# A change to a kernel

A Trainium2 kernel in raw Bass. Each change is traced through the code before it is run; then its result is given, and at the end why.

## The inputs

From the reference program:

~~~python
kernel_name = 'mk_audio_tower_d1_tok_audfeat1024_r4_b6c59b'
~~~

The reference program's inputs, by name, type and shape:

~~~text
x: float32 [8, 750, 256]
L0_attn_bind_key: float32 [256]
L0_attn_unbind_key: float32 [256]
L0_attn_gate: float32 [1]
L0_attn_decay: float32 []
L0_ffn_integration_weight: float32 [256]
L0_ffn_mu: float32 [256]
L0_ffn_router_w1: float32 [256, 64]
L0_ffn_router_b1: float32 [64]
L0_ffn_router_w2: float32 [64, 8]
L0_ffn_router_b2: float32 [8]
L0_ffn_halt_w1: float32 [256, 64]
L0_ffn_halt_b1: float32 [64]
L0_ffn_halt_w2: float32 [64, 1]
L0_ffn_halt_b2: float32 [1]
L0_ffn_expert_w1: float32 [8, 512, 64]
L0_ffn_expert_b1: float32 [8, 64]
L0_ffn_expert_w2: float32 [8, 64, 768]
L0_ffn_expert_b2: float32 [8, 768]
L0_ffn_shared_w1: float32 [512, 64]
L0_ffn_shared_b1: float32 [64]
L0_ffn_shared_w2: float32 [64, 768]
L0_ffn_shared_b2: float32 [768]
L0_ffn_shared_weight: float32 []
L0_ffn_refine_w1: float32 [256, 512]
L0_ffn_refine_b1: float32 [512]
L0_ffn_refine_w2: float32 [512, 256]
L0_ffn_refine_b2: float32 [256]
~~~

## The kernel

This version passes the check below. Parts that the changes do not touch are left out, as marked.

~~~python
import concourse.bass as bass
from concourse import mybir
from contextlib import ExitStack
P = 128
BATCH, SEQ, D = 8, 750, 256
SEG, DIL = 256, 2
NS = -(-SEQ // SEG)
NT = BATCH * NS
TAIL = (SEQ - (NS - 1) * SEG + DIL - 1) // DIL
E, HID, REF = 8, 64, 512
KD = D // P
EC = E * HID // P
PC = EC - 1
ORDER = [1, 2, 3, 4, 5, 6, 0, 7]
REP, NREP = 36, 4
MR = (NREP - 1) * REP + E
BR = 3
NX = 2 * NS
LATE = NT - 3
LN_EPS = 1e-5
_KEPT = [[("ident", P)],
         [("part", 3), ("decay", 1), ("gate", 1), ("sw", 1), ("b1r", 1),
# ... lines 23 to 26 left out
_STAGED = [[("bind", KD * D), ("unbind", KD * D)],
# ... lines 28 to 32 left out
_ALL = sum(_KEPT + _STAGED, [])
def _columns(groups):
    return sum(n for group in groups for _, n in group)
def _offsets():
    at, out = 0, {}
    for name, n in _ALL:
        out[name] = (at, n)
        at += n
    return out
OFF = _offsets()
NKEPT, NSTAGED = _columns(_KEPT), _columns(_STAGED)
TAN, RB = BR * BR * D, BR * D
NWORK = NS * (TAN + RB) + 3 * BR * D + 2 * D
class Tile:
    def __init__(self, b, s, low=None):
        self.b, self.s = b, s
        self.n = b * NS + s
        self.low = self.n if low is None else low
        self.x, self.turn = self.n % NX, self.n // NX
    def at(self, k):
        q, s = divmod(self.s + k, NS)
        return Tile(self.b + q, s, self.low + k)
    def exists(self):
        return not isinstance(self.n, int) or 0 <= self.n < NT
    def newest(self):
        return self.n == NT - 1
def passed(eng, sem, tile, back=0, per=1, step=None):
    step = per if step is None else step
    if tile.low - back < 0:
        assert isinstance(tile.n, int)
        return
    eng.wait_ge(sem, (tile.n - back) * per + step)
PARTS = [slice(0, 2), slice(2, EC)]
ENDS = [slice(0, HID), slice(HID, P)]
def audio_layer(nc, x, turned_x, params, out):
    fp32, f32r, bf16 = mybir.dt.float32, mybir.dt.float32r, mybir.dt.bfloat16
    u32 = mybir.dt.uint32
    ALU, ACT, AX = mybir.AluOpType, mybir.ActivationFunctionType, mybir.AxisListType
    ctx = ExitStack()
    with ctx:
        def sb(name, shape, dt=fp32):
            return ctx.enter_context(nc.sbuf_tensor(name, shape, dt))
        def ps(name, cols):
            return ctx.enter_context(nc.psum_tensor(name, [P, cols], fp32))
        def sem(name):
            return ctx.enter_context(nc.semaphore(name))
        par = sb("par", [P, NKEPT])
        work = sb("work", [P, NWORK])
        def pv(name, rows=P):
            a, n = OFF[name]
            return par[0:rows, a:a + n]
        def staged(name, rows=P):
            a, n = OFF[name]
            return work[0:rows, a - NKEPT:a - NKEPT + n]
# ... lines 87 to 93 left out
        w1r = pv("w1r").rearrange("p (k c m) -> p k c m", k=KD, c=1)
# ... lines 95 to 97 left out
        SK = HID + 2
# ... lines 99 to 146 left out
        xfT = sb("xfT", [P, KD, P])
        xj = [sb(f"xj_{w}", [P, KD, 2, P], f32r) for w in ("hi", "lo")]
        rh = sb("rh", [HID, P])
        lg = sb("lg", [P, E])
# ... lines 151 to 176 left out
        both = sb("both", [P, 2, D])
        x2 = sb("x2", [P, D])
        x2T = sb("x2T", [P, KD, P])
        rg = sb("rg", [P, REF // P, P])
        rgp = [sb(f"rg_{w}", [P, REF // P, P], f32r) for w in ("hi", "lo")]
# ... lines 182 to 184 left out
        pb = ps("pb", 512)
        cd = ps("cd", 1024)
        pc, pd = cd[:, 0:512], cd[:, 512:1024]
        def refine_ps(o):
            return ctl[1][:, 512:1024] if o.low < LATE else pd
        def refined(o):
            return ctl[0][:, 3 * D:4 * D] if o.low < LATE else pa[:, 0:D]
# ... lines 192 to 217 left out
        def sides(n, f):
            return slice(0 if n else 1, 2 if f else 1)
        def pairs(tile, j, c):
            return mexp[tile.s][:, :, :].rearrange("p (c j) m -> p j c m", j=2)[:, j, c, :]
        def run(slot):
            for t in range(-3, NT + 3):
                slot(Tile(t // NS, t % NS))
        @block.sync
        def _(sp):
            def load(groups, i, dst, first, done, rows=P):
                a = _columns(groups[0:i])
                z = a + _columns(groups[i:i + 1])
                sp.dma_start(dst[0:rows, a:z], params[0:rows, first + a:first + z]).then_inc(done[i], 16)
            def staging(i, rows=P):
                load(_STAGED, i, work, NKEPT, stage_in, rows)
            def keeping(i):
                load(_KEPT, i, par, 0, par_in)
            def tile_in(tile):
                rows = TAIL if tile.s == NS - 1 else P
                src = x_pairs[bass.ds(tile.b * (SEQ // DIL) + tile.s * P, rows), 0:D]
                sp.dma_start(xa[tile.x][0:rows, :], src).then_inc(x_in[tile.x], 16)
            def turned_in(tile):
                sp.dma_start(xT[tile.s][:, :, :].rearrange("p k m -> p (k m)"),
                             turned_x[bass.ds(tile.n * P, P), :]).then_inc(xT_in[tile.s], 16)
# ... lines 242 to 259 left out
            def slot(t):
                z, o = t.at(4), t.at(-3)
                if z.exists() and z.low > 2:
                    passed(sp, att_ps, z, back=NX)
                    tile_in(z)
                    passed(sp, score_ps, z, back=NS)
                    turned_in(z)
                if o.exists():
                    passed(sp, y_v, o)
                    sp.dma_start(out[bass.ds(o.n * P, P), :], y[o.s][:, :]).then_inc(y_out[o.s], 16)
# ... lines 270 to 273 left out
        def _(pool):
            TT = nc.gpsimd.tensor_tensor
# ... lines 276 to 278 left out
            pool.wait_ge(par_in[1], 16)
            TT(ib[:, :], pv("iw"), pv("rb2"), ALU.mult).then_inc(set_pool, 1)
            pool.wait_ge(set_pool, 2)
            def mask_lo(tile, j, part, done, gl_v, read, back):
                passed(pool, gl_v, tile)
                passed(pool, read, tile, back=back, per=BR, step=j + 2)
                for i, c in enumerate([slice(0, 2), slice(2, PC)] if j == 0 else [slice(0, PC)]):
                    passed(pool, me_sb, tile, per=2, step=i + j + 1)
                    TT(hm[1][:, j, c, :], gl[:, c, part, :], pairs(tile, j, c), ALU.mult).then_inc(done, 1)
            def refine_lo(o):
                passed(pool, rgh_sb, o)
                passed(pool, rl2_ps, o, back=1)
                TT(rgp[1][:, :, :], rg[:, :, :], rgp[0][:, :, :].bitcast(fp32), ALU.subtract).then_inc(rgl_g, 1)
            def state_lo(tile, part, src, hi_sb, done, joint):
                passed(pool, hi_sb, tile)
                passed(pool, e_ps, joint, back=1, per=2)
                TT(xj[1][:, :, part, :], src[:, 0:KD, :], xj[0][:, :, part, :].bitcast(fp32),
                   ALU.subtract).then_inc(done, 1)
            def slot(t):
                e, f, n, m, o = t.at(2), t.at(1), t.at(-1), t.at(-2), t.at(-3)
                if f.exists():
                    passed(pool, xn_v, f)
                    passed(pool, mv2_v, f, back=1)
                    TT(hx[:, :], h[:, :], xn[:, :], ALU.add).then_inc(hx_g, 1)
                if t.exists():
                    for j in range(2):
                        mask_lo(t, j, 1, hl1_g, gl1_v, *((u2_ps, 2) if m.exists() else (u1_ps, 1)))
                if f.exists():
                    passed(pool, mv2_v, f)
                    TT(vpe2[:, :], mv2[:, 1:2], eps_t[:, :], ALU.add).then_inc(vpe2_g, 1)
                    passed(pool, vpe2_g, f)
                    TT(rs2[:, :], vpe2[:, :], mhalf_t[:, :], ALU.pow).then_inc(rs2_g, 1)
# ... lines 311 to 316 left out
                if f.exists():
                    passed(pool, mask_v, f)
                    passed(pool, y_v, f, back=NX)
                    TT(base[f.x][:, :], h2[:, :], xf[f.s][:, :], ALU.add).then_inc(bs_g, 1)
                    passed(pool, bs_g, f)
                    TT(base[f.x][:, :], base[f.x][:, :], ib[:, :], ALU.add).then_inc(base_g, 1)
                    passed(pool, x1_v, f, back=NS)
                    TT(u0[f.s][:, :], xf[f.s][:, :], pv("mu"), ALU.subtract).then_inc(u0_g, 1)
                if n.exists() and t.exists():
                    passed(pool, x1_v, n)
                    TT(vu[n.s][:, 1, :], x1[n.s][:, :], pv("mu"), ALU.subtract).then_inc(u1_g, 1)
                if n.exists():
                    after = (u1_ps, -1) if t.exists() else (u2_ps, 1)
                    for j in range(2):
                        mask_lo(n, j, 0, hl2_g, gl2_v, *after)
                if t.newest():
                    passed(pool, x1_v, t)
                    TT(vu[t.s][:, 1, :], x1[t.s][:, :], pv("mu"), ALU.subtract).then_inc(u1_g, 1)
                if o.exists() and not t.exists() and not o.newest():
                    refine_lo(o)
                if e.exists():
                    passed(pool, mv1_v, e)
                    TT(vpe1[:, :], mv1[:, 1:2], eps_t[:, :], ALU.add).then_inc(vpe1_g, 1)
                    passed(pool, vpe1_g, e)
                    TT(rs1[:, :], vpe1[:, :], mhalf_t[:, :], ALU.pow).then_inc(rs1_g, 1)
                if t.low == 0:
                    pool.wait_ge(stage_in[4], 16)
                    r2m = staged("r2").rearrange("p (c m) -> p c m", c=REF // P)
                    TT(r2m, r2m, pv("iw").unsqueeze(1).to_broadcast([P, REF // P, D]), ALU.mult).then_inc(set_pool, 1)
                    pool.wait_ge(set_pool, 3)
                    pool.wait_ge(set_act, 6)
# ... lines 348 to 351 left out
        def _(pe):
            mm = nc.tensor.matmul
            pe.wait_ge(par_in[0], 16)
            def bound_and_back(i):
                pe.wait_ge(stage_in[0], 16)
                for q in range(KD):
                    last = mm(pa[:, i * D:(i + 1) * D], bindm[:, q, i * P:(i + 1) * P], unbindm[:, q, :],
                              start=(q == 0), stop=(q == KD - 1))
                last.then_inc(set_pe, 1)
            def hidden(dst, rows, w, chunks, rhs, nk, done=None):
                for c in chunks:
                    for q in range(nk):
                        last = mm(dst[0:rows, c * P:(c + 1) * P], w[:, q, c, :], rhs[:, q, :],
                                  start=(q == 0), stop=(q == nk - 1))
                if done is not None:
                    last.then_inc(done, 1)
            def shared_control(dst, sab, done, ncols):
                for a in range(0, ncols, 512):
                    z = min(ncols, a + 512)
                    mm(dst[:, a:z], sab[:, 0, :], w2sa[:, a:z], start=True, stop=False)
                    last = mm(dst[:, a:z], sab[0:SK, 1, :], w2sb[:, a:z], start=False, stop=True)
                last.then_inc(done, 1)
            def spans(ncols):
                return [(a, min(ncols, a + 512)) for a in range(0, ncols, 512)]
            def expert_hi(dst, j, tile, hi_v, a, z):
                for c in range(PC):
                    if j == 0 and a == 0 and c == 2:
                        passed(pe, hi_v, tile, per=3, step=2)
                    for i in range(2):
                        mm(dst[:, a:z], hm[0][:, j, c, :], w2e[i][:, c, a:z], start=(c == 0 and i == 0), stop=False)
            def expert_end(dst, j, tile, end_v, ncols):
                passed(pe, end_v, tile, per=2, step=j + 1)
                for a, z in spans(ncols):
                    mm(dst[:, a:z], hm[0][:, j, PC, :], w2a[:, 1 + j, a:z], start=False, stop=False)
            def expert_lo(dst, j, tile, lo_g, end_sb, done, ncols):
                rows = MR if j == 0 else P
                passed(pe, lo_g, tile, per=3, step=2 * j + 1)
                for a, z in spans(ncols):
                    for c in range(PC):
                        if j == 0 and a == 0 and c == 2:
                            passed(pe, lo_g, tile, per=3, step=2)
                        mm(dst[:, a:z], hm[1][:, j, c, :], w2e[0][:, c, a:z], start=False, stop=False)
                passed(pe, end_sb, tile, per=2, step=j + 1)
                for a, z in spans(ncols):
                    last = mm(dst[:, a:z], end[tile.s][0:rows, j, :], w2b[0:rows, 1 + j, a:z], start=False, stop=True)
                last.then_inc(done, 1)
            def expert_control(dst, j, tile, hi_v, end_v, lo_g, end_sb, done, ncols):
                for a, z in spans(ncols):
                    expert_hi(dst, j, tile, hi_v, a, z)
                expert_end(dst, j, tile, end_v, ncols)
                expert_lo(dst, j, tile, lo_g, end_sb, done, ncols)
            def turned(n):
                for q in range(2 * KD):
                    src = (x1[n.s] if q < KD else vu[n.s][:, 0, :])[:, (q % KD) * P:(q % KD + 1) * P]
                    last = nc.tensor.transpose(pc[:, q * P:(q + 1) * P], src, ident)
                last.then_inc(x1T_ps, 1)
            def second_turned(m):
                passed(pe, x2_v, m)
                for q in range(KD):
                    last = nc.tensor.transpose(pc[:, q * P:(q + 1) * P], x2[:, q * P:(q + 1) * P], ident)
                last.then_inc(x2T_ps, 1)
            def refine_in(o):
                passed(pe, x2T_sb, o)
                if o.low < LATE:
                    passed(pe, u2_sb, o.at(1), per=BR)
                else:
                    passed(pe, me_sb, Tile(BATCH - 1, NS - 1), per=2)
                passed(pe, rg_sb, o, back=1)
                hidden(refine_ps(o), P, r1, range(REF // P), x2T, KD, rl1_ps)
            def refine_hi(o):
                if o.low == 0:
                    pe.wait_ge(set_pool, 4)
                passed(pe, rgh_sb, o)
                passed(pe, y_v, o, back=1)
                if o.low >= LATE:
                    passed(pe, e_sb, Tile(BATCH - 1, NS - 1).at(2), per=2)
                halves = [range(0, 2), range(2, REF // P)] if o.newest() else [range(REF // P)]
                for i, half in enumerate(halves):
                    if i:
                        passed(pe, rgh_sb, o, step=2)
                    for w in range(2):
                        for c in half:
                            mm(refined(o), rgp[0][:, c, :], r2[w][:, c, :], start=(w == 0 and c == 0), stop=False)
            def refine_lo(o):
                passed(pe, rgl_g, o)
                for c in range(REF // P):
                    if o.newest() and c == 2:
                        passed(pe, rgl_g, o, step=2)
                    last = mm(refined(o), rgp[1][:, c, :], r2[0][:, c, :], start=False, stop=(c == REF // P - 1))
                last.then_inc(rl2_ps, 1)
            def first_layer(dst, wx, w, chunks, n, f, joint, width):
                x = sides(n, f)
# ... lines 444 to 463 left out
            def joint_shared(n, f, joint):
                if n and f:
                    passed(pe, x1h_sb, joint.at(-2))
                    passed(pe, xfh_sb, joint)
                elif n:
                    passed(pe, x1T_sb, joint.at(-2))
                first_layer(pb, w1s_x, w1s, range(1), n, f, joint, 512).then_inc(s_ps, 1)
            def joint_experts(n, f, joint):
                passed(pe, e_sb, joint, back=1, per=2)
                first_layer(pa, w1e_x, w1e, range(EC // 2), n, f, joint, 2 * P).then_inc(e_ps, 1)
                first_layer(pc, w1e_x, w1e, range(EC // 2, EC), n, f, joint, 2 * P).then_inc(e_ps, 1)
            def halted(sh, col, done):
                mm(pb[:, 2 * P + col:2 * P + col + 1], sh[:, :], pv("w2h"), start=True, stop=True).then_inc(done, 1)
            def exponentials_turned(e, f):
                if e.exists():
                    passed(pe, ex_sb, e)
                    if f.exists():
                        passed(pe, e_sb, f, per=2)
                    nc.tensor.transpose(pc[:, 0:P], ex[:, :], ident).then_inc(eT_ps, 1)
            def slot(t):
# ... lines 484 to 513 left out
                if f.exists():
# ... lines 515 to 520 left out
                    for q in range(KD):
                        last = mm(pd[:, 0:D], holo[f.s][:, q, :], mix[:, q, :], start=(q == 0), stop=(q == KD - 1))
                    last.then_inc(retr_ps, 1)
                if o.exists() and t.exists():
                    if f.exists():
                        passed(pe, scan_v, f)
                    else:
                        passed(pe, me_sb, t, per=2)
                    second_turned(o)
                if t.exists():
                    expert_end(ctl[1], 0, t, en1_v, 2 * D)
                    expert_lo(ctl[1], 0, t, hl1_g, eb1_sb, u1_ps, 2 * D)
                if o.exists() and t.exists():
                    refine_in(o)
                if t.exists():
                    passed(pe, hm1_v, t, per=3)
                    passed(pe, u1_sb, t, per=BR, step=1)
                    if t.low == 0:
                        pe.wait_ge(set_dve, 3)
                    expert_hi(ctl[0], 1, t, hm1_v, 0, 2 * D)
                if f.exists():
                    passed(pe, xf_v, f)
                    for q in range(KD):
                        last = nc.tensor.transpose(pd[:, q * P:(q + 1) * P], xf[f.s][:, q * P:(q + 1) * P], ident)
                    last.then_inc(xfT_ps, 1)
                if t.exists():
                    expert_end(ctl[0], 1, t, en1_v, 2 * D)
                    expert_lo(ctl[0], 1, t, hl1_g, eb1_sb, u1_ps, 2 * D)
                if f.exists():
                    passed(pe, xfT_sb, f)
                    passed(pe, xfh_sb, f)
                    if f.low == 0:
                        pe.wait_ge(par_in[1], 16)
                    hidden(pd, HID, w1r, range(1), xfT, KD, rh_ps)
                if n.exists() and t.exists():
                    passed(pe, x1_v, n)
                    if o.exists():
                        passed(pe, x2T_sb, o)
                    elif f.exists():
                        passed(pe, scan_v, f)
                    turned(n)
                if f.exists():
                    passed(pe, rh_sb, f)
                    mm(pd[:, 0:E], rh[:, :], pv("w2r", HID), start=True, stop=True).then_inc(lg_ps, 1)
                if o.exists() and not last_in:
                    refine_hi(o)
                    refine_lo(o)
                if f.exists() or n.exists() and t.exists():
                    if f.low == 0:
                        pe.wait_ge(par_in[2], 16)
                    if f.low == 1:
                        pe.wait_ge(set_dve, 4)
                    if t.exists():
                        passed(pe, th1_sb, t)
                    if m.exists():
                        passed(pe, th2_sb, m)
                    joint_shared(n.exists(), f.exists(), f)
                    joint_experts(n.exists(), f.exists(), f)
                if z.exists():
                    pe.wait_ge(xT_in[z.s], 16 * (z.b + 1))
                    if f.exists():
                        passed(pe, mask_v, f)
                    else:
                        passed(pe, smax_v, z, back=1)
                    for q in range(KD):
                        last = mm(pd[:, 0:P], xT[z.s][:, q, :], xT[z.s][:, q, :], start=(q == 0), stop=(q == KD - 1))
                    last.then_inc(score_ps, 1)
                if n.exists():
                    passed(pe, sl2_v, n)
                    if t.exists():
                        passed(pe, u1_sb, t, per=BR, step=2)
                        passed(pe, rg_sb, n, back=2)
                    else:
                        passed(pe, u2_sb, n, back=1, per=BR)
                    shared_control(ctl[1], sab2, u2_ps, 3 * D)
                    if not f.exists():
                        halted(sh2, 0, halt2_ps)
                if n.exists():
# ... lines 599 to 613 left out
                if e.exists():
# ... lines 615 to 619 left out
                    pe.wait_ge(x_in[e.x], 16 * (e.turn + 1))
                    mm(pd[:, 0:D], eT[:, :], xa[e.x][:, :], start=True, stop=True).then_inc(att_ps, 1)
                    if e.low == 0:
                        bound_and_back(0)
# ... lines 624 to 677 left out
                if m.exists() and not t.exists():
                    passed(pe, x2T_sb, m, back=1)
                    second_turned(m)
                if m.exists() and not f.exists():
                    refine_in(m)
            run(slot)
        @block.scalar
        def _(act):
            AF = nc.scalar.activation
            def rates():
                act.wait_ge(par_in[1], 16)
                AF(dcol, pv("decay"), ACT.Exp, scale=-1.0)
                AF(swc, pv("sw"), ACT.Exp, scale=-1.0).then_inc(set_act, 1)
            def constants():
                AF(identb[:, :], ident, ACT.Copy)
                act.wait_ge(stage_in[1], 16)
                AF(expandb[:, :, :].rearrange("p c m -> p (c m)"), staged("expand", E), ACT.Copy)
                act.wait_ge(stage_in[2], 16)
                AF(w2b[:, :, :].rearrange("p c m -> p (c m)"), staged("w2b"), ACT.Copy).then_inc(set_act, 1)
            def first_weight():
                act.wait_ge(par_in[2], 16)
                AF(w1s_x[0][:, :, :, :], w1s[:, 0:KD, :, :], ACT.Copy)
                AF(w1e_x[0][:, :, :, :], w1e[:, 0:KD, :, :], ACT.Copy).then_inc(set_act, 1)
            def routed_weight():
                act.wait_ge(stage_in[5], 16)
                AF(w2e[0][:, :, :].rearrange("p c m -> p (c m)"), staged("w2e"), ACT.Copy).then_inc(set_act, 1)
            def refine_units(o):
                passed(act, rl1_ps, o)
                passed(act, rgl_g, o, back=1)
                for c in range(REF // P):
                    a = OFF["rb1"][0] + c
                    last = AF(rg[:, c, :], refine_ps(o)[:, c * P:(c + 1) * P], ACT.Gelu, bias=par[:, a:a + 1])
                    if o.newest() and c % 2:
                        last.then_inc(rg_sb, 1)
                        passed(act, rg_sb, o, step=1 + c // 2)
                        passed(act, rl2_ps, o, back=1)
                        AF(rgp[0][:, c - 1:c + 1, :], rg[:, c - 1:c + 1, :], ACT.Copy).then_inc(rgh_sb, 1)
                if not o.newest():
                    last.then_inc(rg_sb, 1)
                    passed(act, rg_sb, o)
                    passed(act, rl2_ps, o, back=1)
                    AF(rgp[0][:, :, :], rg[:, :, :], ACT.Copy).then_inc(rgh_sb, 1)
            def softplus_of(m, t):
                nc.scalar.preload_act_table_set("softplus")
                if m.exists():
                    passed(act, u2_sb, m, per=BR)
                    AF(rb[m.s][:, :, :], rb[m.s][:, :, :], ACT.Softplus).then_inc(sp2_sb, 1)
                if t.exists():
                    passed(act, u1_sb, t, per=BR)
                    passed(act, x1_v, t, back=1)
                    AF(pq[:, :, 0, :], rb[t.s][:, :, :], ACT.Softplus).then_inc(sp1_sb, 1)
            def table_of_gelus():
                nc.scalar.preload_act_table_set("gelu_and_others")
            def state(dst, src, cols, tile, ps_sem, done):
                passed(act, ps_sem, tile)
                AF(dst[:, :, :].rearrange("p k m -> p (k m)"), src[:, 0:cols], ACT.Copy).then_inc(done, 1)
            def state_hi(part, src, tile, done, joint):
                passed(act, e_ps, joint, back=1, per=2)
                AF(xj[0][:, :, part, :], src[:, 0:D].rearrange("p (k m) -> p k m", k=KD), ACT.Copy).then_inc(done, 1)
            def shared_units(tile, part, s_sb, sh, sab, halt_ps, sl_v, joint):
                passed(act, s_ps, joint)
                passed(act, halt_ps, tile, back=1)
                passed(act, sl_v, tile, back=1)
                s = slice(part * P, (part + 1) * P)
                AF(sh[:, :], pb[:, s], ACT.Gelu, bias=pv("b1s"))
                AF(sab[0:HID, :, :], pb[0:HID, s].unsqueeze(1).to_broadcast([HID, 2, P]), ACT.Gelu,
                   bias=pv("b1s", HID)).then_inc(s_sb, 1)
            def expert_units(n, f, joint):
                x = sides(n, f)
                for c in range(EC):
                    passed(act, e_ps, joint, per=2, step=c // 2 + 1)
                    a = OFF["b1e"][0] + c
                    src = (pa, pc)[c // 2][:, (c % 2) * 2 * P:(c % 2 + 1) * 2 * P].rearrange("p (h m) -> p h m", h=2)
                    last = AF(ge[:, c, x, :], src[:, x, :], ACT.Gelu, bias=par[:, a:a + 1])
                    if c % 2:
                        last.then_inc(e_sb, 1)
            def hi_part(tile, part, joint, gh_sb, gl_v):
                passed(act, e_sb, joint, per=2)
                passed(act, gl_v, tile, back=1)
                AF(gh[:, :, part, :], ge[:, :, part, :], ACT.Copy).then_inc(gh_sb, 1)
            def end_hi(tile, j, hi_v, done):
                passed(act, hi_v, tile, per=3, step=2 + j)
                r = ENDS[j]
                AF(end[tile.s][r, j, :], hm[0][r, j, PC, :].bitcast(fp32), ACT.Copy).then_inc(done, 1)
            def unit(tile, j, done, ps_sem, ctl_t, kinds):
                passed(act, ps_sem, tile, per=BR, step=j + 1)
                AF(tan[tile.s][:, 1:kinds, j, :],
                   ctl_t[:, D:kinds * D].rearrange("p (a d) -> p a d", a=kinds - 1), ACT.Tanh, scale=0.5)
                AF(rb[tile.s][:, j, :], ctl_t[:, 0:D], ACT.Copy).then_inc(done, 1)
            def gates(m):
                passed(act, u2_sb, m, per=BR)
                passed(act, tw_sb, m)
                passed(act, w3_v, m)
                passed(act, prod_v, m, back=1)
                for j in range(BR):
                    w = w3[m.s][:, j:j + 1]
                    last = AF(gw[:, j, :], tan[m.s][:, 1, j, :], ACT.Identity, scale=w, bias=w)
                last.then_inc(gate_sb, 1)
            def halts(tile, col, th, halt_ps, done):
                passed(act, halt_ps, tile)
                AF(th[:, tile.s:tile.s + 1], pb[:, 2 * P + col:2 * P + col + 1], ACT.Tanh, scale=0.5,
                   bias=hb2h).then_inc(done, 1)
            def softmaxed(e):
                nc.scalar.preload_act_table_set("exp_and_others")
                passed(act, smax_v, e)
                passed(act, eT_ps, e, back=1)
                AF(ex[:, :], sc[:, :], ACT.Exp, scale=-1.0, bias=nmx[:, e.s:e.s + 1],
                   accum_out=esum[:, e.s:e.s + 1]).then_inc(ex_sb, 1)
            def slot(t):
                z, e, f, n, m, o = t.at(3), t.at(2), t.at(1), t.at(-1), t.at(-2), t.at(-3)
                last_in = n.exists() and not t.exists()
                if f.exists() and f.low == 0:
                    table_of_gelus()
                    constants()
                if t.exists():
                    if t.low == 0:
                        act.wait_ge(set_dve, 3)
                    if t.low == 2:
                        act.wait_ge(set_pool, 4)
                    passed(act, sums_v, t, back=NS)
                    unit(t, 0, u1_sb, u1_ps, ctl[0], 2)
                    if m.exists():
                        gates(m)
                if o.exists() and t.exists():
                    passed(act, rl1_ps, o, back=1)
                    state(x2T, pc, D, o, x2T_ps, x2T_sb)
                if t.exists():
                    end_hi(t, 0, hm1_v, eb1_sb)
                    halts(t, 1, th1, halt1_ps, th1_sb)
                    if m.exists() and not n.newest():
                        halts(m, 0, th2, halt2_ps, th2_sb)
                    end_hi(t, 1, hm1_v, eb1_sb)
                    unit(t, 1, u1_sb, u1_ps, ctl[1], 2)
                if t.exists() and e.exists():
                    table_of_gelus()
                if o.exists():
                    if m.exists() and not n.exists():
                        softplus_of(m, t)
                        passed(act, rl1_ps, o, back=1)
                        state(x2T, pc, D, o, x2T_ps, x2T_sb)
                        table_of_gelus()
                    refine_units(o)
                if f.exists():
                    passed(act, e_ps, f, back=1, per=2)
                    passed(act, rh_ps, f, back=1)
                    passed(act, xfl_g, f, back=1)
                    state(xfT, pd, D, f, xfT_ps, xfT_sb)
                    state_hi(1, pd, f, xfh_sb, f)
                    passed(act, rh_ps, f)
                    AF(rh[:, :], pd[0:HID, 0:P], ACT.Gelu, bias=pv("b1r", HID)).then_inc(rh_sb, 1)
                    if f.low == 0:
                        routed_weight()
                if t.exists():
                    unit(t, 2, u1_sb, u1_ps, ctl[0], 2)
                if n.exists() and t.exists():
                    passed(act, e_ps, f, back=1, per=2)
                    passed(act, x1l_g, n, back=1)
                    state(x1T, pc, 2 * D, n, x1T_ps, x1T_sb)
                    if f.exists():
                        state_hi(0, pc, n, x1h_sb, f)
                if t.exists():
                    softplus_of(m, t)
                    table_of_gelus()
                if n.exists() and t.exists():
                    shared_units(n, 0, s2_sb, sh2, sab2, halt2_ps, sl2_v, f)
                elif f.exists():
                    shared_units(f, 1, s1_sb, sh1, sab1, halt1_ps, sl1_v, f)
                if f.exists() or n.exists() and t.exists():
                    if t.exists():
                        passed(act, hm1_v, t, per=3)
                        passed(act, gl1_v, t)
                    if m.exists():
                        passed(act, gl2_v, m)
                    expert_units(n.exists(), f.exists(), f)
                if n.exists() and t.exists():
                    hi_part(n, 0, f, gh2_sb, gl2_v)
                if e.exists():
                    passed(act, eT_ps, e)
                    passed(act, att_ps, e, back=1)
                    AF(eT[:, :], pc[:, 0:P], ACT.Copy).then_inc(eT_sb, 1)
                if n.exists():
                    passed(act, pq1_v, n)
                    unit(n, 0, u2_sb, u2_ps, ctl[1], 3)
                if f.exists() and n.exists():
                    shared_units(f, 1, s1_sb, sh1, sab1, halt1_ps, sl1_v, f)
                if n.exists():
                    end_hi(n, 0, hm2_v, eb2_sb)
                    if not f.exists():
                        halts(n, 0, th2, halt2_ps, th2_sb)
                    if t.newest():
# ... lines 868 to 872 left out
                if e.exists():
                    passed(act, att_ps, e)
                    passed(act, rinv_v, e)
                    passed(act, hx_g, e, back=1)
                    AF(h[:, :], pd[:, 0:D], ACT.Copy, scale=rinv[:, :]).then_inc(h_sb, 1)
                if f.exists():
                    passed(act, mT_ps, f)
                    passed(act, u2_ps, f, back=NS, per=BR)
                    AF(end[f.s][0:MR, :, :], pc[0:MR, 0:2 * P].rearrange("p (j m) -> p j m", j=2), ACT.Copy)
                    AF(maskT[:, :, :].rearrange("p j m -> p (j m)"), pc[0:E, 0:2 * P], ACT.Copy).then_inc(mT_sb, 1)
                if f.exists():
                    hi_part(f, 1, f, gh1_sb, gl1_v)
# ... lines 885 to 898 left out
                if f.exists():
                    passed(act, en2_v, f, back=NS, per=2)
                    passed(act, hl2_g, f, back=NS, per=3)
                    for i, (lo, hi) in enumerate(((0, 4), (4, 8))):
                        passed(act, me_ps, f, per=2, step=i + 1)
                        AF(mexp[f.s][:, lo:hi, :].rearrange("p c m -> p (c m)"), cd[:, lo * P:hi * P],
                           ACT.Copy).then_inc(me_sb, 1)
                    if f.low == 0:
                        act.wait_ge(stage_in[3], 16)
                        AF(w2a[:, :, :].rearrange("p c m -> p (c m)"), staged("w2a"), ACT.Copy).then_inc(set_act, 1)
                        first_weight()
                if t.newest() or m.exists() and not n.exists():
# ... lines 911 to 914 left out
                if t.low == 0:
                    act.wait_ge(set_pool, 3)
                    AF(r2[0][:, :, :].rearrange("p c m -> p (c m)"), staged("r2"), ACT.Copy).then_inc(set_act, 1)
            run(slot)
        @block.vector
        def _(dve):
            V = nc.vector
            links = [0]
            def link(ins):
                links[0] += 1
                ins.then_inc(dve_link, 1)
                dve.wait_ge(dve_link, links[0])
# ... lines 927 to 937 left out
            def rates():
                dve.wait_ge(par_in[1], 16)
                dve.wait_ge(set_act, 1)
                link(V.tensor_scalar(dcol, dcol, 1.0, None, ALU.add))
                link(V.reciprocal(dcol, dcol))
                link(V.tensor_scalar(decays[:, :], decays[:, :], dcol, None, ALU.mult))
            def branch_rates():
                link(V.tensor_scalar(swc, swc, 1.0, None, ALU.add))
                link(V.reciprocal(swc, swc))
                link(V.tensor_scalar(omsw, swc, -1.0, 1.0, ALU.mult, ALU.add))
                V.tensor_scalar(homsw, omsw, 0.5, None, ALU.mult)
                link(V.tensor_scalar(nomsw, omsw, -0.5, None, ALU.mult))
                for s in range(NS):
                    link(V.tensor_copy(w3[s][:, 0:1], swc))
                link(V.tensor_scalar(hb2h, pv("hb2"), 0.5, None, ALU.mult))
            part = [par[:, OFF["part"][0] + i:OFF["part"][0] + i + 1] for i in range(3)]
            def gated_mix():
                dve.wait_ge(set_pe, 2)
                V.tensor_scalar(mix[:, :, :].rearrange("p k m -> p (k m)"), pa[:, :], pv("gate"), None,
                                ALU.mult).then_inc(set_dve, 1)
            def shared_weight_low(ks):
                dve.wait_ge(set_act, 2)
                w2bm = staged("w2b").rearrange("p (k m) -> p k m", k=3)
                for k in ks:
                    last = V.scalar_tensor_tensor(w2b[:, k, :], w2b[:, k, :].bitcast(fp32), part[k], w2bm[:, k, :],
                                                  ALU.mult, ALU.add)
                return last
            def first_weight_low():
                dve.wait_ge(set_act, 5)
                V.tensor_tensor(w1s_x[1][:, :, :, :], w1s[:, 0:KD, :, :], w1s_x[0][:, :, :, :].bitcast(fp32), ALU.subtract)
                V.tensor_tensor(w1e_x[1][:, :, :, :], w1e[:, 0:KD, :, :], w1e_x[0][:, :, :, :].bitcast(fp32),
                                ALU.subtract).then_inc(set_dve, 1)
            def routed_weight_low():
                dve.wait_ge(set_act, 3)
                flat = [w[:, :, :].rearrange("p c m -> p (c m)") for w in w2e]
                V.tensor_tensor(flat[1], staged("w2e"), flat[0].bitcast(fp32), ALU.subtract).then_inc(set_dve, 1)
            def shared_lo(tile, s_sb, sh, sab, done):
                passed(dve, s_sb, tile)
                V.tensor_tensor(sab[HID:P, 0, :], sh[0:HID, :], sab[0:HID, 0, :].bitcast(fp32), ALU.subtract).then_inc(done, 1)
            def mask_hi(tile, j, part, joint, done, read, back):
                passed(dve, read, tile, back=back, per=BR, step=j + 2)
                for i, c in enumerate(PARTS if j == 0 else [slice(0, EC)]):
                    passed(dve, me_sb, tile, per=2, step=i + j + 1)
                    passed(dve, e_sb, joint, per=2, step=i + j + 1)
                    V.tensor_tensor(hm[0][:, j, c, :], ge[:, c, part, :], pairs(tile, j, c), ALU.mult).then_inc(done, 1)
            def end_lo(tile, j, part, gl_v, hi_v, done):
                passed(dve, gl_v, tile)
                passed(dve, hi_v, tile, per=3, step=2 + j)
                r = ENDS[j]
                V.tensor_tensor(hm[0][ENDS[1 - j], j, PC, :], gl[r, PC, part, :], mexp[tile.s][r, 2 * PC + j, :],
                                ALU.mult).then_inc(done, 1)
            def part_lo(tile, part, gh_sb, gl_v, read):
                passed(dve, gh_sb, tile)
                passed(dve, read, tile, back=1, per=3)
                V.tensor_tensor(gl[:, :, part, :], ge[:, :, part, :], gh[:, :, part, :].bitcast(fp32),
                                ALU.subtract).then_inc(gl_v, 1)
            def last_refine_lo(o):
                passed(dve, rl2_ps, o, back=1)
                for i in range(2):
                    passed(dve, rgh_sb, o, step=1 + i)
                    c = slice(2 * i, 2 * i + 2)
                    V.tensor_tensor(rgp[1][:, c, :], rg[:, c, :], rgp[0][:, c, :].bitcast(fp32),
                                    ALU.subtract).then_inc(rgl_g, 1)
            def output(o):
                passed(dve, rl2_ps, o)
                passed(dve, base_g, o)
                if o.b > 0:
                    dve.wait_ge(y_out[o.s], 16 * o.b)
                V.tensor_tensor(y[o.s][:, :], refined(o), base[o.x][:, :], ALU.add).then_inc(y_v, 1)
            def gated(t):
                passed(dve, sp1_sb, t)
                V.scalar_tensor_tensor(pq[:, :, 1, :], tan[t.s][:, 1, :, :], 1.0, pq[:, :, 0, :], ALU.add,
                                       ALU.mult).then_inc(pq1_v, 1)
            def weighted(t):
                passed(dve, pq1_v, t)
                link(V.tensor_scalar(acc[:, :, :], pq[:, 0, :, :], w3[t.s][:, 0:1], None, ALU.mult))
                for j in range(1, BR):
                    link(V.scalar_tensor_tensor(acc[:, :, :], pq[:, j, :, :], w3[t.s][:, j:j + 1], acc[:, :, :],
                                                ALU.mult, ALU.add))
            def moved(t):
                passed(dve, th1_sb, t)
                link(V.tensor_scalar(nh[:, :], th1[:, t.s:t.s + 1], -0.5, -0.5, ALU.mult, ALU.add))
                passed(dve, u0_g, t)
                link(V.scalar_tensor_tensor(vu[t.s][:, :, :], acc[:, :, :], nh[:, :],
                                            u0[t.s][:, :].unsqueeze(1).to_broadcast([P, 2, D]), ALU.mult, ALU.mult))
                V.scalar_tensor_tensor(x1[t.s][:, :], vu[t.s][:, 1, :], 0.05, xf[t.s][:, :], ALU.mult,
                                       ALU.add).then_inc(x1_v, 1)
            def gates(m):
                if m.low == 0:
                    dve.wait_ge(set_pool, 4)
                passed(dve, u2_sb, m, per=BR)
                if m.low < NT - 2:
                    passed(dve, gate_sb, m)
                    return
                for j in range(BR):
                    last = V.tensor_scalar(gw[:, j, :], tan[m.s][:, 1, j, :], 1.0, w3[m.s][:, j:j + 1], ALU.add, ALU.mult)
                link(last)
            def velocity_gates(m):
                V.scalar_tensor_tensor(tan[m.s][:, 0, :, :], tan[m.s][:, 2, :, :], 1.0, gw[:, :, :], ALU.add, ALU.mult)
            def products(m):
                passed(dve, sp2_sb, m)
                V.tensor_tensor(tan[m.s][:, 1, :, :], rb[m.s][:, :, :], gw[:, :, :], ALU.mult).then_inc(prod_v, 1)
                passed(dve, prod_v, m)
            def summed(m):
                link(V.tensor_tensor(both[:, :, :], tan[m.s][:, 0:2, 0, :], tan[m.s][:, 0:2, 1, :], ALU.add))
                V.tensor_tensor(both[:, :, :], both[:, :, :], tan[m.s][:, 0:2, 2, :], ALU.add).then_inc(sums_v, 1)
            def second_moved(m):
                passed(dve, u1_g, m)
                passed(dve, sums_v, m)
                link(V.tensor_tensor(both[:, :, :], both[:, :, :], vu[m.s][:, :, :], ALU.mult))
                passed(dve, th2_sb, m)
                V.tensor_scalar(h2c[:, :], th2[:, m.s:m.s + 1], 0.025, 0.025, ALU.mult, ALU.add)
                link(V.scalar_tensor_tensor(t1[:, :], both[:, 0, :], 0.5, both[:, 1, :], ALU.mult, ALU.subtract))
                passed(dve, x2T_ps, m, back=1)
                V.scalar_tensor_tensor(x2[:, :], t1[:, :], h2c[:, :], x1[m.s][:, :], ALU.mult,
                                       ALU.add).then_inc(x2_v, 1)
            def slot(t):
                z, e, f, n, m, o = t.at(3), t.at(2), t.at(1), t.at(-1), t.at(-2), t.at(-3)
                last_in = n.exists() and not t.exists()
                if f.exists():
                    passed(dve, xnT_ps, f)
                    for q in range(KD):
# ... lines 1060 to 1062 left out
                        last = V.tensor_tensor_scan(holo[f.s][:, q, :], decays[:, :], pc[:, q * P:(q + 1) * P], carry,
                                                    ALU.mult, ALU.add)
                    last.then_inc(scan_v, 1)
                    if f.low == 0:
# ... lines 1067 to 1069 left out
                    mask_hi(t, 1, 1, t, hm1_v, last_ps, back)
                    for j in range(2):
                        end_lo(t, j, 1, gl1_v, hm1_v, en1_v)
                if f.exists():
                    passed(dve, retr_ps, f)
                    passed(dve, hx_g, f)
                    passed(dve, base_g, f, back=1)
                    link(V.tensor_tensor(h2[:, :], pd[:, 0:D], hx[:, :], ALU.add))
                    link(V.bn_stats(st[:, :], h2[:, :]))
                    passed(dve, rs2_g, f, back=1)
                    V.bn_aggr(mv2[:, :], st[:, :]).then_inc(mv2_v, 1)
                if n.exists() and t.exists():
                    weighted(n)
                if f.exists():
                    passed(dve, rs2_g, f)
                    passed(dve, mv2_v, f)
                    V.tensor_scalar(xf[f.s][:, :], h2[:, :], mv2[:, 0:1], rs2[:, :], ALU.subtract,
                                    ALU.mult).then_inc(xf_v, 1)
                    if f.low == 0:
                        branch_rates()
                        shared_weight_low(range(1))
                    if f.low == 1:
                        first_weight_low()
                if n.exists() and t.exists():
                    moved(n)
                if m.exists() and not last_in:
                    gates(m)
                    velocity_gates(m)
                if f.exists():
                    passed(dve, lg_ps, f)
                    link(V.tensor_tensor(lg[:, :], pd[:, 0:E], pv("b2r"), ALU.add))
                    link(V.max(top[:, :], lg[:, :]))
                    second = top[:, 1:2]
                    V.tensor_scalar(over[:, :], lg[:, :], second, None, ALU.is_gt)
                    V.tensor_scalar(tied[:, :], lg[:, :], second, None, ALU.is_equal)
                    link(V.tensor_scalar(need[:, :], top[:, 0:1], second, 1.0, ALU.is_equal, ALU.add))
                    link(V.tensor_tensor_scan(count[:, :], ones[:, 0:E], tied[:, :], 0.0, ALU.mult, ALU.add))
                    link(V.scalar_tensor_tensor(chosen[:, :], count[:, :], need[:, :], tied[:, :], ALU.is_le, ALU.mult))
                    link(V.tensor_tensor(chosen[:, :], chosen[:, :], over[:, :], ALU.add))
                    link(V.tensor_tensor_scan(place[:, :], ones[:, 0:E], chosen[:, :], 0.0, ALU.mult, ALU.add))
                    passed(dve, mT_ps, f, back=1)
                    copies = [P, NREP, E]
                    for j in range(2):
                        last = V.scalar_tensor_tensor(
                            mask[:, j, :].rearrange("p (r m) -> p r m", r=NREP)[:, :, 0:E],
                            place[:, :].unsqueeze(1).to_broadcast(copies), float(j + 1),
                            chosen[:, :].unsqueeze(1).to_broadcast(copies), ALU.is_equal, ALU.mult)
                    last.then_inc(mask_v, 1)
                    link(V.scalar_tensor_tensor(side[:, :], place[:, :], 1.5, chosen[:, :], ALU.subtract, ALU.mult))
                    passed(dve, tw_sb, f, back=1)
                    V.scalar_tensor_tensor(side[:, :], lg[:, :], -2.0, side[:, :], ALU.mult, ALU.mult,
                                           accum_out=dif[:, :]).then_inc(dif_v, 1)
                    if f.low == 0:
                        shared_weight_low(range(1, 2))
                if o.exists() and t.exists():
                    output(o)
                if m.exists() and not last_in and not t.newest():
                    products(m)
                    summed(m)
                if t.newest():
                    gated(t)
                    weighted(t)
                if n.exists() and t.exists():
                    shared_lo(n, s2_sb, sh2, sab2, sl2_v)
                    mask_hi(n, 0, 0, f, hm2_v, u1_ps, -1)
                if t.newest():
                    moved(t)
                if z.exists():
# ... lines 1138 to 1158 left out
                if f.exists():
# ... lines 1160 to 1164 left out
                    V.tensor_scalar(w3[f.s][:, 1:2], tw[:, :], homsw, homsw, ALU.mult, ALU.add)
                    V.tensor_scalar(w3[f.s][:, 2:3], tw[:, :], nomsw, homsw, ALU.mult, ALU.add).then_inc(w3_v, 1)
                    passed(dve, w3_v, f)
                if e.exists():
# ... lines 1169 to 1201 left out
def _pack(i):
# ... lines 1203 to 1235 left out
    twice = lambda w: np.tile(w, (P // HID, 1))
# ... lines 1237 to 1253 left out
def _turned(x):
    import numpy as np
    rows = np.zeros((BATCH, NS * P, D), np.float32)
    rows[:, 0:SEQ // DIL] = x[:, ::DIL]
    tiles = rows.reshape(NT, P, KD, P).transpose(0, 3, 2, 1)
    return np.ascontiguousarray(tiles).reshape(NT * P, KD * P)
def kernel(**inputs):
# ... lines 1261 to 1268 left out
    args = [nc.dram_tensor(n, a.shape, _mybir.dt.from_np(a.dtype), kind="ExternalInput").ap()
            for n, a in arrays.items()]
    out = nc.dram_tensor("out_dram", (NT * P, D), _mybir.dt.float32, kind="ExternalOutput").ap()
# ... lines 1272 to 1275 left out
~~~

## The check

Each version is built for the chip and then run in the instruction-level simulator with its race detector on. The run must end, and the outputs must be finite and agree with the reference within bounds. A version can fail by a data race, a semaphore race, a deadlock, NaN or inf, wrong values, a read of memory that it has not written, or a refusal by the build. The simulator fills memory that was never written with NaN and refuses most reads of bytes that still belong to an earlier tile. The race detector takes semaphore waits and drains, with what follows from them, as order. Queue order serves between TensorE's matmuls and transposes, except in the row-tile case below; on another engine it does not order a compute instruction's write after an earlier compute instruction's read, whatever the distance. It also counts as data races, when nothing orders them, two engines on one PSUM bank and 32-partition quadrant, reads included; two matmuls from different row tiles of one tiling mode into one bank and quadrant; and two Pool instructions in which different Q7 cores both read or both write the same 16 partitions, the cores being counted from each operand's start partition. A wait on an engine's compute instruction covers its earlier compute instructions. Most reads of SBUF or PSUM bytes last written under another tensor's name are refused, padding included.

## Change 1, to the kernel above

~~~diff
--- before.py
+++ after.py
@@ -548,10 +548,9 @@
                     expert_lo(ctl[0], 1, t, hl1_g, eb1_sb, u1_ps, 2 * D)
                 if f.exists():
                     passed(pe, xfT_sb, f)
-                    passed(pe, xfh_sb, f)
                     if f.low == 0:
                         pe.wait_ge(par_in[1], 16)
-                    hidden(pd, HID, w1r, range(1), xfT, KD, rh_ps)
+                    hidden(pd[:, D:D + P], HID, w1r, range(1), xfT, KD, rh_ps)
                 if n.exists() and t.exists():
                     passed(pe, x1_v, n)
                     if o.exists():
@@ -561,7 +560,7 @@
                     turned(n)
                 if f.exists():
                     passed(pe, rh_sb, f)
-                    mm(pd[:, 0:E], rh[:, :], pv("w2r", HID), start=True, stop=True).then_inc(lg_ps, 1)
+                    mm(pd[:, D + P:D + P + E], rh[:, :], pv("w2r", HID), start=True, stop=True).then_inc(lg_ps, 1)
                 if o.exists() and not last_in:
                     refine_hi(o)
                     refine_lo(o)
@@ -714,9 +713,10 @@
                         AF(rgp[0][:, c - 1:c + 1, :], rg[:, c - 1:c + 1, :], ACT.Copy).then_inc(rgh_sb, 1)
                 if not o.newest():
                     last.then_inc(rg_sb, 1)
-                    passed(act, rg_sb, o)
-                    passed(act, rl2_ps, o, back=1)
-                    AF(rgp[0][:, :, :], rg[:, :, :], ACT.Copy).then_inc(rgh_sb, 1)
+            def refine_rounded(o):
+                passed(act, rg_sb, o)
+                passed(act, rl2_ps, o, back=1)
+                AF(rgp[0][:, :, :], rg[:, :, :], ACT.Copy).then_inc(rgh_sb, 1)
             def softplus_of(m, t):
                 nc.scalar.preload_act_table_set("softplus")
                 if m.exists():
@@ -817,14 +817,18 @@
                         state(x2T, pc, D, o, x2T_ps, x2T_sb)
                         table_of_gelus()
                     refine_units(o)
+                    if not f.exists() and not o.newest():
+                        refine_rounded(o)
                 if f.exists():
                     passed(act, e_ps, f, back=1, per=2)
                     passed(act, rh_ps, f, back=1)
                     passed(act, xfl_g, f, back=1)
                     state(xfT, pd, D, f, xfT_ps, xfT_sb)
+                    if o.exists():
+                        refine_rounded(o)
                     state_hi(1, pd, f, xfh_sb, f)
                     passed(act, rh_ps, f)
-                    AF(rh[:, :], pd[0:HID, 0:P], ACT.Gelu, bias=pv("b1r", HID)).then_inc(rh_sb, 1)
+                    AF(rh[:, :], pd[0:HID, D:D + P], ACT.Gelu, bias=pv("b1r", HID)).then_inc(rh_sb, 1)
                     if f.low == 0:
                         routed_weight()
                 if t.exists():
@@ -1097,7 +1101,7 @@
                     velocity_gates(m)
                 if f.exists():
                     passed(dve, lg_ps, f)
-                    link(V.tensor_tensor(lg[:, :], pd[:, 0:E], pv("b2r"), ALU.add))
+                    link(V.tensor_tensor(lg[:, :], pd[:, D + P:D + P + E], pv("b2r"), ALU.add))
                     link(V.max(top[:, :], lg[:, :]))
                     second = top[:, 1:2]
                     V.tensor_scalar(over[:, :], lg[:, :], second, None, ALU.is_gt)
~~~

### Trace

1. The hunks, in the diff's order.
 - PE, `f` block: `passed(pe, xfh_sb, f)` is removed. The router's hidden product moves from `pd[0:64, 0:128]` to `pd[0:64, 256:384]`.
 - PE, router logits: `pd[:, 0:E]` becomes `pd[:, D + P:D + P + E]`, columns 384 to 391.
 - ACT, `refine_units`: the rounding copy into `rgp[0]` for a tile that is not the newest, with its waits on `rg_sb` and `rl2_ps` and its increment of `rgh_sb`, moves into `refine_rounded`.
 - ACT, `slot`: `refine_rounded(o)` runs at once where `f` does not exist and `o` is not the newest. Otherwise it runs between `state(xfT, ...)` and `state_hi(1, pd, ...)`.
 - ACT: the `rh` Gelu reads `pd[0:HID, D:D + P]`.
 - DVE: the `lg` add reads `pd[:, D + P:D + P + E]`.

2. Sizes. D = 256, P = 128, E = 8, HID = 64, NS = 3, NT = 24, LATE = 21. `cd` has 1024 fp32 columns, two banks of 2 KiB per partition, and `pd = cd[:, 512:1024]` is the second of them. Columns 384 to 391 lie inside its 512. `pd[:, D:D + P]` passed as `dst` is then cut by `dst[0:rows, c * P:(c + 1) * P]` with c = 0 and rows = 64, so its shape is [64, 128]. The output starts at partition 0, its addresses are 4-byte aligned and it stays inside one bank. The new operands are legal.

3. Are the moved bytes written before they are read? The `rh` Gelu waits with `passed(act, rh_ps, f)`, and `rh_ps` comes from the last matmul of `hidden` into columns 256 to 383. The `lg` add waits `passed(dve, lg_ps, f)`, which the logit matmul into 384 to 391 increments. Writer and reader use the same columns in both cases, so values and initialisation hold.

4. Who else uses the `pd` bank around `hidden`? PE writes `pd[:, q * P:(q + 1) * P]` for q = 0, 1, columns 0 to 255 on 128 partitions, and increments `xfT_ps`. ACT then reads these columns twice: `state(xfT, pd, D, f, xfT_ps, xfT_sb)` and `state_hi(1, pd, f, xfh_sb, f)`, whose source is `src[:, 0:D]`. Each read increments its own semaphore. The old product overwrote columns 0 to 127 and waited for both reads. The new product touches other columns and waits only `passed(pe, xfT_sb, f)`.

5. Does disjointness of columns suffice? The Trainium skill's PSUM page says that a TensorE write and a ScalarE read in one bank and 32-partition quadrant collide even at disjoint columns, and that the guard belongs on bank × quadrant. `hidden` writes partitions 0 to 63, quadrants 0 and 1. `state_hi` reads partitions 0 to 127, all four quadrants. They share the `pd` bank in quadrants 0 and 1. An order between them is therefore needed.

6. Does another wait supply that order? Take the first trip, t = -1, f = 0.
 - PE: the `xfT_ps` transposes; the `t` block is skipped, since t does not exist; then `passed(pe, xfT_sb, f)` with value 1, `pe.wait_ge(par_in[1], 16)`, then `hidden`.
 - ACT: `state` raises `xfT_sb` to 1; `o` does not exist, so no `refine_rounded`; `state_hi` follows and raises `xfh_sb` to 1; then the wait on `rh_ps`.
 `par_in[1]` is a DMA semaphore with no tie to `state_hi`. A wait on `xfT_sb` covers `state` and what ACT did before it, while `state_hi` comes after it. In the other direction, `state_hi` waits only `e_ps` with back = 1, which is skipped at f = 0, and not `rh_ps` of this tile. Neither instruction precedes the other by any semaphore. PE is released at the completion of `state`, just when ACT turns to `state_hi`, so overlap is also likely in time.

7. A middle trip, t = 10, f = 11, o = 7. ACT runs `state`, then `refine_rounded(7)`, then `state_hi`. The rounding copy delays `state_hi` further past `xfT_sb`, so PE's `hidden` for tile 11 may run under the copy or under `state_hi`. PE's `expert_lo(ctl[0], 1, ...)` comes before the wait and involves only ACT work preceding `state_hi`: the `end` copies. The order is still absent. On the last trip with f, t = 22, f = 23, the same pair stands.

8. Are the later accesses to the bank ordered? The logit matmul waits `passed(pe, rh_sb, f)`, and the `rh` Gelu comes after `state_hi` on ACT, so that wait covers both. The `lg` add on DVE waits `lg_ps`; PE's next write to `pd`, the scores, waits `passed(pe, mask_v, f)`, which lies behind the add. This part closes. `start=True` clears the bank's written bits in the quadrants written, but no accumulation is open in `pd` then: the transposes are finished, and the product ended with its own stop.

9. Could the moved rounding deadlock? With f present and o present (t = 3 to 22), `refine_rounded` now stands behind `xfT_ps` of f. PE issues those transposes after `refine_in(o)` and before `refine_hi(o)`, whose `rgh_sb` wait is the only printed PE wait on the copy. The transposes need `xf_v`, which needs `rs2_g` from Pool, computed in its printed code before the left-out stretch where a refine_lo could wait for `rgh_sb`. `rl2_ps` with back = 1 came in the previous slot. `hidden` no longer waits for `state_hi`. The printed lines show no cycle.

10. Is the copy made exactly once per tile? o = 0 to 19 go through the `f` block (t = 3 to 22). o = 20, 21, 22 (t = 23 to 25) take `if not f.exists() and not o.newest()`. o = 23 (t = 26) uses the halves inside `refine_units`. The counts of `rgh_sb` match. `rg` is not rewritten before the copy: the next `refine_units` comes later on ACT and waits `rgl_g`, which depends on the copy. `refine_ps(o)` is `pd` only for o ≥ 21, when f is gone, so it never meets the `f` block.

11. Weighing. The moved columns, the logits and the moved copy hold on the printed lines. The removed wait leaves PE's write of `pd[0:64, 256:384]` and ACT's read of `pd[:, 0:256]` unordered in one bank and two shared quadrants, from f = 0 on every schedule. The check counts that as a data race. No earlier failure was found; wrong values or a hang have no printed cause. The expectation is a reported PSUM bank conflict between `hidden` and `state_hi`.

Verdict before the run: it fails with a data race (chance of passing: 4 in 100).

### Result

The version failed with a data race.

~~~text
PsumBankConflict: PSUM bank conflict (core 0): PE WRITE(cd) and the earlier Activation READ(cd) both use PSUM bank 7, partitions 0-31, and nothing orders them: the earlier instruction is Activation instruction #11 and engine PE is only synchronized with Activation instructions through #10.
Prior Instruction I-6868 : ACT Activation out=[dt.float32r@xj_hi_set+128:[[512, 128], [256, 2], [1, 128]]] in=[dt.float32@cd_set+512:[[1024, 128], [1, 256]], 0, 1, 0] func=ActivationFunctionType.Copy  update:S[xfh_sb]++1
Current Instruction I-1403 :  PE Matmult wait:S[par_in1]>=16 out=[dt.float32@cd_set+768:[[1024, 64], [1, 128]]] in=[dt.float32@xfT_set:[[256, 128], [1, 128]], dt.float32@par_set+930:[[4642, 128], [1, 64]]] start_tensor_calc=True stop_tensor_calc=False tile_size=(128, 64) tile_position=(0, 0) 
~~~

## Why change 1 failed

Another version passed the same check. Against the failing version:

~~~diff
--- before.py
+++ after.py
@@ -548,9 +548,14 @@
                     expert_lo(ctl[0], 1, t, hl1_g, eb1_sb, u1_ps, 2 * D)
                 if f.exists():
                     passed(pe, xfT_sb, f)
+                    if t.exists():
+                        passed(pe, th1_sb, t)
+                    if m.exists():
+                        passed(pe, th2_sb, m)
+                    passed(pe, s1_sb, f, back=1)
                     if f.low == 0:
                         pe.wait_ge(par_in[1], 16)
-                    hidden(pd[:, D:D + P], HID, w1r, range(1), xfT, KD, rh_ps)
+                    hidden(pb[:, 3 * P:4 * P], HID, w1r, range(1), xfT, KD, rh_ps)
                 if n.exists() and t.exists():
                     passed(pe, x1_v, n)
                     if o.exists():
@@ -560,7 +565,8 @@
                     turned(n)
                 if f.exists():
                     passed(pe, rh_sb, f)
-                    mm(pd[:, D + P:D + P + E], rh[:, :], pv("w2r", HID), start=True, stop=True).then_inc(lg_ps, 1)
+                    passed(pe, xfh_sb, f)
+                    mm(pd[:, 0:E], rh[:, :], pv("w2r", HID), start=True, stop=True).then_inc(lg_ps, 1)
                 if o.exists() and not last_in:
                     refine_hi(o)
                     refine_lo(o)
@@ -828,7 +834,7 @@
                         refine_rounded(o)
                     state_hi(1, pd, f, xfh_sb, f)
                     passed(act, rh_ps, f)
-                    AF(rh[:, :], pd[0:HID, D:D + P], ACT.Gelu, bias=pv("b1r", HID)).then_inc(rh_sb, 1)
+                    AF(rh[:, :], pb[0:HID, 3 * P:4 * P], ACT.Gelu, bias=pv("b1r", HID)).then_inc(rh_sb, 1)
                     if f.low == 0:
                         routed_weight()
                 if t.exists():
@@ -1101,7 +1107,7 @@
                     velocity_gates(m)
                 if f.exists():
                     passed(dve, lg_ps, f)
-                    link(V.tensor_tensor(lg[:, :], pd[:, D + P:D + P + E], pv("b2r"), ALU.add))
+                    link(V.tensor_tensor(lg[:, :], pd[:, 0:E], pv("b2r"), ALU.add))
                     link(V.max(top[:, :], lg[:, :]))
                     second = top[:, 1:2]
                     V.tensor_scalar(over[:, :], lg[:, :], second, None, ALU.is_gt)
~~~

The removed wait `passed(pe, xfh_sb, f)` was the only order between ACT's second read of `pd[:, 0:256]` and PE's `hidden`. `state` increments `xfT_sb` (ACT #10), and `state_hi` follows as #11. PE waits for `xfT_sb`, then for `par_in[1]`, which is a DMA count, and writes `pd[0:64, 256:384]`. The message names this pair: the read at `cd_set+512`, 256 columns on 128 partitions, and the write at `cd_set+768`, 128 columns on 64. The `par_in1` wait places it at f = 0. The columns are disjoint, but the bank is the same and quadrants 0 and 1 are shared. The Trainium skill's PSUM page gives the rule: guard by bank × quadrant, not by address. The message applies it.

The repair is a cure. `hidden` writes `pb[:, 3 * P:4 * P]` and the `rh` Gelu reads it there. The waits on `th1_sb`, `th2_sb` and `s1_sb` put PE behind ACT's earlier `pb` reads. The added `xfh_sb` wait before the logits is already implied by `rh_sb`, since that Gelu follows `state_hi` on ACT.

A chip would be exposed too: the PSUM page reports error 1004 and mostly wrong data for a read that overlaps such a write. Whether these two overlap on silicon was not run.

The trace in hindsight. The forecast was right. Step 6 decided it: `xfT_sb` covers `state` but not `state_hi`, and `par_in[1]` has no tie to ACT. Step 5 supplied the bank × quadrant rule. The message confirms the pair, the offsets, the 64 and 128 partitions, and f = 0. The f = 11 and f = 23 cases in step 7 were not run, and the likely overlap in time in step 6 is an estimate. Steps 8 and 9 rest partly on left-out PE and Pool lines. The passing version keeps `refine_rounded` and ran to the end, which settles the deadlock doubt of step 9 for the simulator. No second fault was named.

To carry over. When a matmul output moves to other columns of the same PSUM bank and a wait is dropped as no longer needed, check every other engine's access to that bank in the quadrants written. A wait on the first of two reads by an engine does not cover the second.
